# A change to a kernel

A Trainium2 kernel in raw Bass. Each change is traced through the code before it is run; then its result is given, and at the end why.

## The inputs

From the reference program:

~~~python
kernel_name = 'mk_xattn_seq_d1_seqx_r2_59d396'
~~~

The reference program's inputs, by name, type and shape:

~~~text
x: float32 [16, 100, 640]
ctx_768: float32 [16, 722, 384]
L0_xattn_Wq: float32 [640, 640]
L0_xattn_Wk: float32 [384, 640]
L0_xattn_Wv: float32 [384, 640]
L0_xattn_Wq_ca: float32 [4, 640]
L0_xattn_Wk_ca: float32 [384, 640]
L0_xattn_Wv_ca: float32 [384, 640]
L0_xattn_Wout: float32 [640, 640]
L0_xattn_b_out: float32 [640]
~~~

## The kernel

This version passes the check below. Parts that the changes do not touch are left out, as marked.

~~~python
from contextlib import ExitStack
import concourse.bass as bass
from concourse import mybir
F32 = mybir.dt.float32
F32R = mybir.dt.float32r
ALU = mybir.AluOpType
ACT = mybir.ActivationFunctionType
AX = mybir.AxisListType
B, S, H = 16, 100, 640
HEADS = 8
D = H // HEADS
C = 384
T = 4
KEYS = 722 - T
NT = B * S
R = HEADS * S
HT = HEADS * T
ST = 3 * HT
SCALE = float(D) ** -0.5
CT = C // 128
FT = H // 128
KT = 6
KP = (KEYS + KT - 1) // KT
KPAD = KT * KP
HALF = KPAD // 2
RH = R // 2
GT = 4 * S
STK = 3 * D // 2
EX = STK - D
SLOTS = 4
def pieces(f):
    found = []
    for h in range(HEADS):
        lo, hi = max(128 * f, D * h), min(128 * (f + 1), D * (h + 1))
        if lo < hi:
            found.append((h, lo - D * h, lo - 128 * f, hi - lo))
# ... lines 37 to 47 left out
def wait_apart(eng, sem, value, passed):
    eng.wait_ge(sem, value)
    eng.sem_inc(passed, 1)
def products(a, b):
    return ((a[0], b[0]), (a[0], b[1]), (a[1], b[0]))
def build(nc, x, xT, encT, encN, caT, asel, Wq, WqT, Wk, Wv, WqcaBD, Wkca, Wvca, Wout, bout, out):
    q_d = nc.dram_tensor("q_split", [2, H, NT], F32R).ap()
    g_d = nc.dram_tensor("g_split", [2, HT, NT], F32R).ap()
    v2_d = nc.dram_tensor("v2_split", [2, B, T, H], F32R).ap()
    m_d = nc.dram_tensor("m_split", [2, B, D, HEADS * HT], F32R).ap()
    hs_d = nc.dram_tensor("hs_all", [H, NT], F32).ap()
    with ExitStack() as keep:
        Wv_s = [keep.enter_context(nc.sbuf_tensor(f"Wv_{p}", [128, CT, H], F32R)) for p in "hl"]
        ident = keep.enter_context(nc.sbuf_tensor("ident", [128, 128], F32))
        headmask = keep.enter_context(nc.sbuf_tensor("headmask", [ST, HEADS], F32))
        wk_keep = keep.enter_context(nc.sbuf_tensor("Wk_keep", [128, 2 * CT * H], F32R))
        eT_keep = keep.enter_context(nc.sbuf_tensor("encT_keep", [128, 2 * CT * KEYS], F32R))
        Wk_s = [wk_keep[:, p * CT * H:(p + 1) * CT * H].rearrange("p (c n) -> p c n", c=CT) for p in range(2)]
        Wo_s = [t[:, 0:FT * H].rearrange("p (c n) -> p c n", c=FT) for t in (wk_keep, eT_keep)]
        prepare_weights(nc, Wk_s, Wv_s, ident, headmask, caT, WqT, Wk, Wv, Wkca, Wvca, v2_d, m_d)
        project_queries(nc, xT, Wq, WqcaBD, q_d, g_d)
        attend(nc, Wk_s, Wv_s, Wo_s, eT_keep, ident, headmask, x, encT, encN, asel, Wout, q_d, g_d, v2_d, m_d, hs_d)
        project_out(nc, Wo_s, x, bout, hs_d, out)
def prepare_weights(nc, Wk_s, Wv_s, ident, headmask, caT, WqT, Wk, Wv, Wkca, Wvca, v2_d, m_d):
    with ExitStack() as ctx:
        def sb(name, shape, dt=F32):
            return ctx.enter_context(nc.sbuf_tensor(name, shape, dt))
        def sem(name):
            return ctx.enter_context(nc.semaphore(name))
        shapes = {
            "caT": ([128, CT, B * T], caT.rearrange("(c p) n -> p c n", p=128)),
            "Wkca": ([128, CT, H], Wkca.rearrange("(c p) n -> p c n", p=128)),
            "WqT": ([D, HEADS, H], WqT.rearrange("(h d) n -> d h n", d=D)),
            "Wvca": ([128, CT, H], Wvca.rearrange("(c p) n -> p c n", p=128)),
            "Wk": ([128, CT, H], Wk.rearrange("(c p) n -> p c n", p=128)),
            "Wv": ([128, CT, H], Wv.rearrange("(c p) n -> p c n", p=128)),
# ... lines 84 to 87 left out
        raws = [sb(f"raw{j}", [128, size]) for j in range(RING)]
        split = {}
        for n in order:
            s = shapes[n][0]
            if n == "Wv":
                split[n] = [w[:, :, :] for w in Wv_s]
            elif n == "Wk":
                split[n] = Wk_s
            else:
                split[n] = [sb(f"{n}_{p}", s, F32R)[:, :, :] for p in "hl"]
        k2T = [sb(f"k2T_{p}", [D, HEADS, B * T], F32R) for p in "hl"]
        v2 = [sb(f"v2_{p}", [B * T, H], F32R) for p in "hl"]
        M = [sb(f"M_{p}", [D, B, HEADS, HT], F32R) for p in "hl"]
# ... lines 101 to 112 left out
        with nc.Block() as block:
# ... lines 114 to 145 left out
            def ps_m(h1):
                return psum[h1 % 4][0:D, :].rearrange("d (h b t) -> d h b t", h=HEADS, b=B)
            @block.scalar
            def _(act):
                def high(k):
                    n = order[k]
                    act.wait_ge(s_raw[k % RING], 16 * (k // RING + 1))
                    nc.scalar.activation(split[n][0], rawview(n), ACT.Copy).then_inc(s_hi, 1)
# ... lines 154 to 156 left out
                nc.scalar.activation(k2T[0][:, :, :], psum[0][0:D, :].rearrange("d (h n) -> d h n", h=HEADS),
                                     ACT.Copy, scale=SCALE).then_inc(s_k2hi, 1)
                high(3)
                for j in range(2):
                    act.wait_ge(s_v2, j + 1)
                    nc.scalar.activation(v2[0][:, j * 320:(j + 1) * 320], psum[2 + j][0:B * T, 0:320],
                                         ACT.Copy).then_inc(s_v2hi, 1)
                for k in range(4, len(order)):
                    high(k)
                for h1 in range(HEADS):
                    act.wait_ge(s_m, h1 + 1)
                    nc.scalar.activation(m_view(0, h1), ps_m(h1), ACT.Copy).then_inc(s_mhi, 1)
            @block.vector
            def _(dve):
                def low(k):
                    n = order[k]
                    dve.wait_ge(s_hi, k + 1)
                    nc.vector.tensor_tensor(split[n][1], rawview(n), split[n][0], ALU.subtract).then_inc(s_lo, 1)
# ... lines 175 to 177 left out
                nc.vector.scalar_tensor_tensor(out=k2T[1][:, :, :].rearrange("d h n -> d (h n)"), in0=psum[0][0:D, :],
# ... lines 179 to 192 left out
            def _(pe):
                pe.wait_ge(s_lo, order.index("Wkca") + 1)
                for h in range(HEADS):
                    n = 0
                    for c in range(CT):
                        for w, a in products(split["Wkca"], split["caT"]):
                            mm = pe.matmul(psum[0][0:D, h * B * T:(h + 1) * B * T], w[:, c, h * D:(h + 1) * D],
                                           a[:, c, :], start=(n == 0), stop=(n == 3 * CT - 1))
# ... lines 201 to 203 left out
                for j in range(2):
                    n = 0
                    for c in range(CT):
                        for a, w in products(split["caT"], split["Wvca"]):
                            mm = pe.matmul(psum[2 + j][0:B * T, 0:320], a[:, c, :], w[:, c, j * 320:(j + 1) * 320],
                                           start=(n == 0), stop=(n == 3 * CT - 1))
# ... lines 210 to 213 left out
                for h1 in range(HEADS):
                    if h1 >= 4:
                        pe.wait_ge(s_mlo, h1 - 3)
                    for h in range(HEADS):
                        for n, (w, k) in enumerate(products(split["WqT"], k2T)):
                            mm = pe.matmul(psum[h1 % 4][0:D, h * B * T:(h + 1) * B * T],
                                           w[:, h, h1 * D:(h1 + 1) * D], k[:, h, :], start=(n == 0), stop=(n == 2))
                    mm.then_inc(s_m, 1)
def project_queries(nc, xT, Wq, WqcaBD, q_d, g_d):
    with ExitStack() as ctx:
        def sb(name, shape, dt=F32):
            return ctx.enter_context(nc.sbuf_tensor(name, shape, dt))
# ... lines 226 to 228 left out
        wraw, graw = sb("wq_raw", [128, FT, H]), sb("wg_raw", [128, FT, HT])
        wq = [sb(f"wq_{p}", [128, FT, H], F32R) for p in "hl"]
        wg = [sb(f"wg_{p}", [128, FT, HT], F32R) for p in "hl"]
        xraw = sb("xT_raw", [128, FT, GT])
        xs = [sb(f"xT_{p}", [128, FT, GT], F32R) for p in "hl"]
        qs = [sb(f"q_{p}", [128, FT, GT], F32R) for p in "hl"]
        gs = [sb(f"g_{p}", [HT, GT], F32R) for p in "hl"]
# ... lines 236 to 242 left out
        with nc.Block() as block:
# ... lines 244 to 261 left out
            def _(act):
                act.wait_ge(s_w, 32)
                nc.scalar.activation(wq[0][:, :, :], wraw[:, :, :], ACT.Copy).then_inc(s_whi, 1)
                nc.scalar.activation(wg[0][:, :, :], graw[:, :, :], ACT.Copy).then_inc(s_whi, 1)
                def group(g, first):
# ... lines 267 to 269 left out
                    for c in range(FT):
                        nc.scalar.activation(xs[0][:, c, :], xraw[:, c, :], ACT.Copy).then_inc(s_xhi, 1)
                    if not first:
                        act.wait_ge(s_qst, 16 * STORES * g)
                    for j in range(FT):
                        act.wait_ge(s_q, NP * g + j + 1)
                        nc.scalar.activation(qs[0][:, j, :], ps[j][:, 0:GT], ACT.Copy, scale=SCALE).then_inc(s_qhi, 1)
                    act.wait_ge(s_q, NP * g + NP)
                    nc.scalar.activation(gs[0][:, :], ps[FT][0:HT, 0:GT], ACT.Copy, scale=SCALE).then_inc(s_qhi, 1)
# ... lines 279 to 310 left out
                            for a, b in products(w, xs):
                                mm = pe.matmul(ps[j][0:M, 0:GT], a, b[:, c, :], start=(n == 0), stop=(n == 3 * FT - 1))
                                n += 1
                        mm.then_inc(s_q, 1)
                group(0, True)
                with pe.Fori(1, GROUPS) as g:
                    group(g, False)
def attend(nc, Wk_s, Wv_s, Wo_s, eT_keep, ident, headmask, x, encT, encN, asel, Wout, q_d, g_d, v2_d, m_d, hs_d):
    with ExitStack() as ctx:
        def sb(name, shape, dt=F32):
            return ctx.enter_context(nc.sbuf_tensor(name, shape, dt))
        def pair(name, shape):
            return [sb(f"{name}_{p}", shape, F32R) for p in "hl"]
        def sem(name):
            return ctx.enter_context(nc.semaphore(name))
# ... lines 326 to 334 stand in the diff
        kst = sb("kstack", [STK, 2, SLOTS, KEYS], F32R)
        P = [sb(f"probs{j}", [S, KPAD]) for j in range(PRING)]
# ... lines 337 to 343 stand in the diff
        g = sb("g_in", [ST, S], F32R)
        gbd = sb("gbd", [ST, HEADS, S], F32R)
        v2 = sb("v2bd", [ST, H], F32R)
        Ms = pair("Min", [D, HEADS, HT])
        P1 = sb("P1", [S, HEADS, S])
        P1T = pair("P1T", [S, HEADS, S])
        P2 = sb("P2", [S, HEADS, T])
        P2x3 = sb("P2x3", [S, 3, HEADS, T])
        P2T = sb("P2T", [ST, S], F32R)
        st1 = sb("st1", [S, 3, HEADS])
        st2 = sb("st2", [S, 3, HEADS])
        hs1T = [UT[p][0:D, 1:3, :] for p in range(2)]
# ... lines 356 to 362 stand in the diff
            c2max c2sub c2sum c2inv c2norm p2lo ready wohi wolo passed_sp passed_pool
            encThi encT encNhi encN gbd ahi a xhi xlo v2bd""".split()
        s = {n: sem("s_" + n) for n in names}
        s_lift = [sem(f"s_lift{f}") for f in range(FT)]
        score_slot = [0, 1, 0, 0, 0, 1, 0, 0]
        k_slot = [1, 1, 0, 1, 1]
        def tile_in(h):
            return psS[score_slot[h]][0:S, :, 0:HALF]
        def without_overlap(t, n):
            whole = t[0:n, :, :]
            w = KEYS // 2
            step = list(list(d) for d in whole.ap)
            return bass.AP(whole.tensor, whole.offset, [step[0], [512 + HALF - w, 2], [1, w]])
        def wo_part(k):
# ... lines 377 to 383 stand in the diff
            @block.sync
            def _(sp):
                def free(name, n, first):
                    if not first:
                        wait_apart(sp, s[name], n, s["passed_sp"])
                def load_q(b, first=False):
                    free("scores", HEADS * b, first)
                    for p in range(2):
                        q3 = q_d[p].rearrange("(h d) n -> d h n", d=D)[:, :, bass.ds(b * S, S)]
# ... lines 393 to 401 stand in the diff
                    free("gbd", b, first)
                    for k, p in enumerate((0, 1, 0)):
                        sp.dma_start(raw(g[k * HT:(k + 1) * HT, :]), raw(g_d[p][:, bass.ds(b * S, S)]))\
                          .then_inc(s["gin"], 16)
                    free("a", b, first)
                    sp.dma_start(ar[:, :], asel[bass.ds(b, 1)].rearrange("o p j -> (o p) j")).then_inc(s["ain"], 16)
                    free("xlo", b, first)
                    sp.dma_start(xr[:, :], x[bass.ds(b, 1)].rearrange("o p j -> (o p) j")).then_inc(s["xin"], 16)
                def load_m(b, first=False):
                    free("b2c", b, first)
# ... lines 412 to 419 stand in the diff
                    wait_apart(sp, s["klo"], FT * b + f + 1, s["passed_sp"])
                    for h, r0, a0, n in pieces(f):
                        if h not in heads:
                            continue
                        if h >= SLOTS or not first:
                            wait_apart(sp, s["scores"], HEADS * b + h + 1 - SLOTS, s["passed_sp"])
                        j = h % SLOTS
                        high = kT[f % 2][0][a0:a0 + n, :].rearrange("p (o k) -> p o k", o=1)
                        sp.dma_start(raw(kst[r0:r0 + n, :, j, :]), raw(high.to_broadcast([n, 2, KEYS])))\
                          .then_inc(s_lift[f], 16)
                        for p, r, m in low_pieces(r0, n):
                            sp.dma_start(raw(kst[D + r - EX * p:D + r - EX * p + m, p, j, :]),
                                         raw(kT[f % 2][1][a0 + r - r0:a0 + r - r0 + m, :])).then_inc(s_lift[f], 16)
                def load_v2(b):
                    for k, p in enumerate((0, 0, 1)):
                        src = v2_d[p][bass.ds(b, 1)].to_broadcast([HEADS, T, H])
                        sp.dma_start(raw(v2[k * HT:(k + 1) * HT, :]), raw(src)).then_inc(s["v2in"], 16)
# ... lines 437 to 444 stand in the diff
                lift(0, 0, first=True)
                lift(0, 1, first=True)
# ... lines 447 to 459 stand in the diff
                        wait_apart(sp, s["hsp"], 2 * i, s["passed_sp"])
                    load_v2(i)
                    if not first:
                        store_hs(i - 1, 1)
                    if not last:
                        lift(i + 1, 0)
                        load_m(i + 1)
                        load_q(i + 1)
                        lift(i + 1, 1)
                        lift(i + 1, 2, heads=(3,))
                batch(0, first=True)
                with sp.Fori(1, B - 1) as i:
# ... lines 472 to 480 stand in the diff
            @block.gpsimd
            def _(pool):
                def second(b, first=False):
                    pool.wait_ge(s["gin"], 48 * b + 48)
                    if not first:
                        pool.wait_ge(s["b2s"], 2 * b)
                    nc.gpsimd.tensor_tensor(
                        gbd[:, :, :], g[:, :].rearrange("p (o j) -> p o j", o=1).to_broadcast([ST, HEADS, S]),
                        headmask[:, :].rearrange("p (h o) -> p h o", o=1).to_broadcast([ST, HEADS, S]),
                        ALU.mult).then_inc(s["gbd"], 1)
                    pool.wait_ge(s["gbd"], b + 1)
                    wait_apart(pool, s["ain"], 16 * b + 16, s["passed_pool"])
                    nc.gpsimd.tensor_copy(As[:, :], ar[:, :]).then_inc(s["ahi"], 1)
                    pool.wait_ge(s["ahi"], b + 1)
                    low = slice(2 * HT, ST)
                    nc.gpsimd.tensor_tensor(As[low, :], ar[low, :], As[low, :], ALU.subtract).then_inc(s["a"], 1)
                    pool.wait_ge(s["a"], b + 1)
                    wait_apart(pool, s["xin"], 16 * b + 16, s["passed_pool"])
# ... lines 499 to 504 left out
                def encT_low(b):
                    for c in range(PARTS):
                        pool.wait_ge(s["encThi"], PARTS * b + c + 1)
                        nc.gpsimd.tensor_tensor(eT[1][:, c, :], rawT[:, c, :], eT[0][:, c, :],
                                                ALU.subtract).then_inc(s["encT"], 1)
                        pool.wait_ge(s["encT"], PARTS * b + c + 1)
                def enc_low(b):
                    for c in range(PARTS):
                        ks = slice(c * KQ, (c + 1) * KQ)
                        pool.wait_ge(s["encNhi"], PARTS * b + c + 1)
                        nc.gpsimd.tensor_tensor(eN[1][:, ks, :], rawN[:, ks, :], eN[0][:, ks, :],
                                                ALU.subtract).then_inc(s["encN"], 1)
                        pool.wait_ge(s["encN"], PARTS * b + c + 1)
                def spread_v2(b):
                    pool.wait_ge(s["v2in"], 48 * b + 48)
                    v = v2[:, :].rearrange("p (h d) -> p h d", h=HEADS)
                    nc.gpsimd.tensor_tensor(
                        v, v, headmask[:, :].rearrange("p (h o) -> p h o", o=1).to_broadcast([ST, HEADS, D]),
# ... lines 523 to 534 left out
            def _(pe):
                def scores(i, h):
                    if h == 0:
                        pe.wait_ge(s["qin"], 64 * i + 64)
                        pe.wait_ge(s["klo"], FT * i + 3)
                    if h == 1:
                        pe.wait_ge(s["klo"], FT * i + 2)
                    before = {2: 0, 3: 2, 4: 3, 6: 4, 7: 6}
                    if h in before:
                        pe.wait_ge(s["exp"], HEADS * i + before[h] + 1)
                    if h == 5:
                        pe.wait_ge(s["klo"], FT * i + 5)
                    for f in range(FT):
                        if h in [q[0] for q in pieces(f)]:
                            pe.wait_ge(s_lift[f], 16 * LIFTS[f] * (i + 1))
                    for half in range(2):
                        k0 = half * (KEYS - HALF)
                        for p in range(2):
                            mm = pe.matmul(psS[score_slot[h]][0:S, half, 0:HALF], qst[p][:, h, :],
                                           kst[:, p, h % SLOTS, k0:k0 + HALF], start=(p == 0), stop=(p == 1))
                    mm.then_inc(s["scores"], 1)
                def keys(b, f, first=False):
                    if f == 0:
                        pe.wait_ge(s["encT"], PARTS * (b + 1))
# ... lines 559 to 562 left out
                    if f == 2 and not first:
                        pe.wait_ge(s["exp"], HEADS * b)
                    if f == 3:
                        pe.wait_ge(s["exp"], HEADS * b + 2)
                    if f == 4:
                        pe.wait_ge(s["klo"], FT * b + 4)
                    for half in range(2):
                        k0 = half * (KEYS - HALF)
                        j = 0
                        for c in range(CT):
                            for w, e in products(Wk_s, eT):
                                mm = pe.matmul(psS[k_slot[f]][:, half, 0:HALF], w[:, c, f * 128:(f + 1) * 128],
                                               e[:, c, k0:k0 + HALF], start=(j == 0), stop=(j == 3 * CT - 1))
                                j += 1
                    mm.then_inc(s["kp"], 1)
                def turn(i, h, first=False):
# ... lines 579 to 586 stand in the diff
                    mm.then_inc(s["pt"], 1)
                def context(i, u, first=False):
                    half, c = divmod(u, CT)
                    if u == 0:
                        pe.wait_ge(s["encN"], PARTS * (i + 1))
                        pe.wait_ge(s["ptlo"], HEADS * i + 4)
                    if u == CT:
                        pe.wait_ge(s["ptlo"], HEADS * i + HEADS)
                    if u or not first:
                        pe.wait_ge(s["ulo"], 2 * CT * i + u)
                    j = 0
                    for k in range(KT):
                        for e, a in products(eN, PT):
                            mm = pe.matmul(psB[:, 1, 0:RH], e[:, k, c * 128:(c + 1) * 128],
                                           a[:, k, half * RH:(half + 1) * RH], start=(j == 0), stop=(j == 3 * KT - 1))
                            j += 1
                    mm.then_inc(s["u"], 1)
                def values(i, half, last=False):
                    pe.wait_ge(s["ulo"], 2 * CT * i + CT * (half + 1))
# ... lines 606 to 612 stand in the diff
                        hh = slice((4 * half + h) * D, (4 * half + h + 1) * D)
                        o = psT[0:D, half, h * S:(h + 1) * S]
                        j = 0
                        for c in range(CT):
                            for w, a in products(Wv_s, UT):
                                pe.matmul(o, w[:, c, hh], a[:, c, h * S:(h + 1) * S], start=(j == 0), stop=False)
                                j += 1
                        mm = pe.matmul(o, v2[:, hh], P2T[:, :], start=False, stop=True)
                    mm.then_inc(s["hsp"], 1)
                def b2_scores(i, half, first=False):
                    if half == 0:
                        pe.wait_ge(s["gbd"], i + 1)
                        pe.wait_ge(s["a"], i + 1)
                        if not first:
                            pe.wait_ge(s["p2lo"], i)
                    else:
                        pe.wait_ge(s["b2sub"], 2 * i + 1)
                    pe.matmul(psB[0:S, 0, 0:RH], As[:, :],
# ... lines 631 to 640 left out
                def b2_values(i, half):
# ... lines 642 to 646 left out
                    for h in range(4):
                        hh = 4 * half + h
                        for j, (w, a) in enumerate(products(xs, P1T)):
                            mm = pe.matmul(psB[0:D, 0, h * S:(h + 1) * S],
                                           w[:, hh * D:(hh + 1) * D], a[:, hh, :], start=(j == 0), stop=(j == 2))
# ... lines 652 to 664 left out
                                 ident[0:S, 0:S]).then_inc(s["b2t2"], 1)
                def batch(i, first=False, last=False):
                    if not first:
                        context(i - 1, 3)
                        values(i - 1, 0)
                    turn(i, 0, first)
                    scores(i, 2)
                    keys(i, 3)
                    b2_scores(i, 0, first)
                    if not first:
                        context(i - 1, 4)
                    turn(i, 1)
                    scores(i, 3)
                    b2_scores(i, 1)
                    keys(i, 4)
                    turn(i, 2)
# ... lines 681 to 694 stand in the diff
                    turn(i, 5)
                    scores(i, 7)
                    b2_values(i, 1)
                    context(i, 0, first)
                    if not last:
                        keys(i + 1, 1)
                    turn(i, 6)
                    b2_scores2(i)
                    context(i, 1)
                    if not last:
                        keys(i + 1, 2)
                    turn(i, 7)
                    b2_turn2(i)
                    context(i, 2)
                    if not last:
                        scores(i + 1, 0)
                        scores(i + 1, 1)
                for f in range(3):
                    keys(0, f, first=True)
                scores(0, 0)
                scores(0, 1)
# ... lines 716 to 718 left out
                batch(B - 1, last=True)
# ... lines 720 to 723 left out
                values(B - 1, 1, last=True)
            @block.scalar
            def _(act):
                def expo(i, h, first=False):
                    act.wait_ge(s["negmax"], HEADS * i + h + 1)
                    if h >= PRING:
                        act.wait_ge(s["pt"], HEADS * i + h + 1 - PRING)
                    elif h < 2 and not first:
                        act.wait_ge(s["pt"], HEADS * i - 1 + h)
                    nc.scalar.activation(halves(P[h % PRING][:, 0:KEYS]), without_overlap(psS[score_slot[h]], S),
                                         ACT.Exp, bias=negmax[:, h:h + 1],
                                         accum_out=total[:, h:h + 1]).then_inc(s["exp"], 1)
                def pt_high(i, h):
                    act.wait_ge(s["pt"], HEADS * i + h + 1)
                    nc.scalar.activation(
                        PT[0][:, :, h * S:(h + 1) * S].rearrange("p (a k) n -> p a k n", a=2),
                        psT[0:KP, :, 0:3 * S].rearrange("p a (k n) -> p a k n", k=3), ACT.Copy).then_inc(s["pthi"], 1)
                def k_high(b, f, first=False):
# ... lines 742 to 745 left out
                        act.wait_ge(s_lift[4 - f], 16 * LIFTS[4 - f] * b)
                    nc.scalar.activation(halves(kT[f % 2][0][:, :]), without_overlap(psS[k_slot[f]], 128),
                                         ACT.Copy).then_inc(s["khi"], 1)
                def encT_high(b, c):
                    if c == 0:
                        act.wait_ge(s["rawT"], 16 * b + 16)
                    nc.scalar.activation(eT[0][:, c, :], rawT[:, c, :], ACT.Copy).then_inc(s["encThi"], 1)
                def enc_high(b, c):
                    if c == 0:
                        act.wait_ge(s["rawN"], 16 * b + 16)
                    ks = slice(c * KQ, (c + 1) * KQ)
                    nc.scalar.activation(eN[0][:, ks, :], rawN[:, ks, :], ACT.Copy).then_inc(s["encNhi"], 1)
                def u_high(i, u):
                    act.wait_ge(s["u"], 2 * CT * i + u + 1)
                    if u == CT:
                        act.wait_ge(s["hsp"], 2 * i + 1)
# ... lines 762 to 769 stand in the diff
                def b2_pt_high(i, half):
                    act.wait_ge(s["b2t"], 2 * i + half + 1)
                    nc.scalar.activation(P1T[0][:, 4 * half:4 * half + 4, :].rearrange("p h j -> p (h j)"),
                                         psB[0:S, 0, 0:RH], ACT.Copy).then_inc(s["p1hi"], 1)
                def b2_hs_high(i, half):
                    act.wait_ge(s["b2pv"], 2 * i + half + 1)
                    nc.scalar.activation(hs1T[0][:, half, :], psB[0:D, 0, 0:RH], ACT.Copy).then_inc(s["hs1hi"], 1)
                def b2_exp2(i):
                    act.wait_ge(s["c2sub"], i + 1)
                    nc.scalar.activation(P2[:, :, :], P2[:, :, :], ACT.Exp).then_inc(s["b2exp2"], 1)
                def b2_pt2_high(i):
# ... lines 781 to 787 stand in the diff
                        u_high(i - 1, 3)
                        hs_out(i - 1, 0)
                    pt_high(i, 0)
                    expo(i, 2)
                    k_high(i, 3)
                    if not first:
                        u_high(i - 1, 4)
                    pt_high(i, 1)
# ... lines 796 to 828 stand in the diff
                    pt_high(i, 6)
                    b2_exp2(i)
                    u_high(i, 1)
                    if not last:
                        k_high(i + 1, 2)
                    pt_high(i, 7)
                    b2_pt2_high(i)
                    u_high(i, 2)
                    if not last:
                        expo(i + 1, 0)
                        expo(i + 1, 1)
                nc.scalar.activation(st2[:, 2, :], ident[0:S, 0:HEADS], ACT.Copy).then_inc(s["hsout"], 1)
                for c in range(PARTS):
                    encT_high(0, c)
                for f in range(3):
                    k_high(0, f, first=True)
                expo(0, 0, first=True)
                expo(0, 1, first=True)
# ... lines 847 to 849 left out
                batch(B - 1, last=True)
# ... lines 851 to 858 left out
            def _(dve):
                def rowmax(i, h):
                    dve.wait_ge(s["scores"], HEADS * i + h + 1)
                    nc.vector.tensor_reduce(negmax[:, h:h + 1], tile_in(h), AX.XY, ALU.max,
                                            negate=True).then_inc(s["negmax"], 1)
                def norm(i, h):
# ... lines 865 to 867 left out
                    nc.vector.tensor_scalar(P[h % PRING][:, 0:KEYS], P[h % PRING][:, 0:KEYS], inv[:, h:h + 1],
                                            None, ALU.mult).then_inc(s["norm"], 1)
                def pt_low(i, h):
                    dve.wait_ge(s["pthi"], HEADS * i + h + 1)
                    o = [PT[p][:, :, h * S:(h + 1) * S].rearrange("p (a k) n -> p a k n", a=2) for p in range(2)]
                    nc.vector.tensor_tensor(
                        o[1], psT[0:KP, :, 0:3 * S].rearrange("p a (k n) -> p a k n", k=3), o[0],
                        ALU.subtract).then_inc(s["ptlo"], 1)
# ... lines 876 to 879 left out
                def u_low(i, u):
                    dve.wait_ge(s["uhi"], 2 * CT * i + u + 1)
                    nc.vector.tensor_tensor(UT[1][:, u % CT, :], psB[:, 1, 0:RH], UT[0][:, u % CT, :],
                                            ALU.subtract).then_inc(s["ulo"], 1)
                def b2_less_max(i, half):
                    dve.wait_ge(s["b2s"], 2 * i + half + 1)
                    v = psB[0:S, 0, 0:RH].rearrange("p (h j) -> p h j", h=4)
# ... lines 887 to 892 left out
                def b2_norm(i):
                    dve.wait_ge(s["b2exp"], i + 1)
                    nc.vector.tensor_reduce(st1[:, 1, :], P1[:, :, :], AX.X, ALU.add).then_inc(s["b2sum"], 1)
                    dve.wait_ge(s["b2sum"], i + 1)
                    nc.vector.reciprocal(st1[:, 2, :], st1[:, 1, :]).then_inc(s["b2inv"], 1)
                    dve.wait_ge(s["b2inv"], i + 1)
                    nc.vector.tensor_tensor(
                        P1[:, :, :], P1[:, :, :],
                        st1[:, 2, :].rearrange("p (h o) -> p h o", o=1).to_broadcast([S, HEADS, S]),
                        ALU.mult).then_inc(s["b2norm"], 1)
                def b2_pt_low(i, half):
                    dve.wait_ge(s["p1hi"], 2 * i + half + 1)
                    o = [P1T[p][:, 4 * half:4 * half + 4, :].rearrange("p h j -> p (h j)") for p in range(2)]
                    nc.vector.tensor_tensor(o[1], psB[0:S, 0, 0:RH], o[0], ALU.subtract).then_inc(s["p1lo"], 1)
                def b2_hs_low(i, half):
                    dve.wait_ge(s["hs1hi"], 2 * i + half + 1)
                    nc.vector.tensor_tensor(hs1T[1][:, half, :], psB[0:D, 0, 0:RH], hs1T[0][:, half, :],
# ... lines 910 to 933 left out
                def wo_low(k):
                    dve.wait_ge(s["wohi"], k + 1)
                    nc.vector.tensor_tensor(Wo_s[1][:, wo_part(k), :], wo_raw(k), Wo_s[0][:, wo_part(k), :],
                                            ALU.subtract).then_inc(s["wolo"], 1)
                def batch(i, first=False, last=False):
                    norm(i, 0)
                    if not first:
                        u_low(i - 1, 3)
                    norm(i, 1)
                    pt_low(i, 0)
                    rowmax(i, 2)
                    k_low(i, 3)
                    b2_less_max(i, 0)
                    if not first:
                        u_low(i - 1, 4)
                    norm(i, 2)
                    pt_low(i, 1)
                    rowmax(i, 3)
# ... lines 952 to 970 stand in the diff
                        k_low(i + 1, 0)
                    pt_low(i, 5)
                    rowmax(i, 7)
                    b2_hs_low(i, 1)
                    norm(i, 7)
                    u_low(i, 0)
                    if not last:
                        k_low(i + 1, 1)
                    pt_low(i, 6)
                    b2_less_max2(i)
                    u_low(i, 1)
                    b2_norm2(i)
                    if not last:
                        k_low(i + 1, 2)
                    pt_low(i, 7)
                    b2_pt2_low(i)
                    u_low(i, 2)
                    if not last:
                        rowmax(i + 1, 0)
                        rowmax(i + 1, 1)
                for j in range(PRING):
                    nc.vector.memset(P[j][:, KEYS:KPAD], 0.0).then_inc(s["hs" if j == 0 else "ready"], 1)
                for f in range(3):
                    k_low(0, f)
                rowmax(0, 0)
                rowmax(0, 1)
# ... lines 997 to 999 left out
                batch(B - 1, last=True)
                wo_low(0)
                u_low(B - 1, 3)
                u_low(B - 1, 4)
                u_low(B - 1, 5)
                wo_low(1)
def project_out(nc, wo, x, bout, hs_d, out):
    with ExitStack() as ctx:
        def sb(name, shape, dt=F32):
            return ctx.enter_context(nc.sbuf_tensor(name, shape, dt))
# ... lines 1010 to 1012 left out
        HW = H // 2
        hsr = [sb(f"hsT_raw{j}", [128, FT, 128]) for j in range(2)]
        hsT = [[sb(f"hsT{j}_{p}", [128, FT, 128], F32R) for p in "hl"] for j in range(2)]
        xin = [sb(f"x_in{j}", [128, H]) for j in range(2)]
        res = [sb(f"res{j}", [128, H]) for j in range(2)]
        bias = sb("bias", [128, H])
# ... lines 1019 to 1023 left out
        with nc.Block() as block:
            @block.sync
            def _(sp):
# ... lines 1027 to 1032 left out
                sp.dma_start(bias[:, :], bout.rearrange("(o n) -> o n", o=1).to_broadcast([128, H])).then_inc(s_b, 16)
# ... lines 1034 to 1040 left out
            def _(act):
                def load_x(r, j, n=128):
                    act.dma_start(xin[j][0:n, :], x2[bass.ds((2 * r + j) * 128, n), :]).then_inc(s_x[j], 16)
                def high(r, j, n=128, first=False):
# ... lines 1045 to 1047 left out
                    nc.scalar.activation(hsT[j][0][:, :, 0:n], hsr[j][:, :, 0:n], ACT.Copy).then_inc(s_hi, 1)
# ... lines 1049 to 1088 left out
            def _(dve):
# ... lines 1090 to 1093 left out
                def finish(r, j, n=128, first=False):
# ... lines 1095 to 1097 left out
                    v = [t[0:n, :].rearrange("p (a k) -> p a k", a=2) for t in (res[j], bias, xin[j])]
# ... lines 1099 to 1117 left out
def kernel(x, ctx_768, L0_xattn_Wq, L0_xattn_Wk, L0_xattn_Wv, L0_xattn_Wq_ca, L0_xattn_Wk_ca, L0_xattn_Wv_ca,
# ... lines 1119 to 1127 left out
    enc, ca = ctx[:, :KEYS], ctx[:, KEYS:]
    encN = _np.zeros((B, KPAD, C), x.dtype)
    encN[:, :KEYS] = enc
    picked = _np.linspace(0, C - 1, S).astype(_np.int64)
    wg = _np.zeros((H, HT), x.dtype)
    for h in range(HEADS):
        wg[h * D:(h + 1) * D, h * T:(h + 1) * T] = Wq_ca[:, h * D:(h + 1) * D].T
    laid = {
        "x": x,
        "xT": x.reshape(NT, H).T,
        "encT": enc.transpose(0, 2, 1),
        "encN": encN,
        "caT": ca.reshape(B * T, C).T,
# ... lines 1141 to 1157 left out
    args.append(nc.dram_tensor("out_0_dram", (B, S, H), F32, kind="ExternalOutput").ap())
# ... lines 1159 to 1161 left out
~~~

## The check

Each version is built for the chip and then run in the instruction-level simulator with its race detector on. The run must end, and the outputs must be finite and agree with the reference within bounds. A version can fail by a data race, a semaphore race, a deadlock, NaN or inf, wrong values, a read of memory that it has not written, or a refusal by the build. The simulator fills memory that was never written with NaN and refuses most reads of bytes that still belong to an earlier tile.

## Change 1, to the kernel above

~~~diff
--- before.py
+++ after.py
@@ -326,9 +326,9 @@
         PRING = 3
         PARTS = CT
         KQ = KT // PARTS
-        enc_raw = sb("enc_raw", [128, max(CT * KEYS, KT * C)])
-        rawT = enc_raw[:, 0:CT * KEYS].rearrange("p (c k) -> p c k", c=CT)
-        rawN = enc_raw[0:KP, 0:KT * C].rearrange("p (k c) -> p k c", k=KT)
+        encT_raw, enc_raw = sb("encT_raw", [128, CT * KEYS]), sb("enc_raw", [128, KT * C])
+        rawT = encT_raw[:, :].rearrange("p (c k) -> p c k", c=CT)
+        rawN = enc_raw[0:KP, :].rearrange("p (k c) -> p k c", k=KT)
         eT = [eT_keep[:, p * CT * KEYS:(p + 1) * CT * KEYS].rearrange("p (c k) -> p c k", c=CT) for p in range(2)]
         eN = pair("encN", [KP, KT, C])
         kT = [pair(f"kT{j}", [128, KEYS]) for j in range(2)]
@@ -337,7 +337,7 @@
         PT = pair("PT", [KP, KT, R])
         UT = pair("UT", [128, CT, RH])
         qst = pair("qstack", [STK, HEADS, S])
-        hs = sb("hs", [D, 2, RH])
+        hs = sb("hs", [D, RH])
         negmax, total, inv = sb("negmax", [S, HEADS]), sb("total", [S, HEADS]), sb("inv", [S, HEADS])
         xr, xs = sb("x_raw", [S, H]), pair("x", [S, H])
         ar, As = sb("a_raw", [ST, S]), sb("a", [ST, S], F32R)
@@ -356,7 +356,7 @@
         psS = [ctx.enter_context(nc.psum_tensor(f"psS{j}", [128, 2, 512], F32)) for j in range(2)]
         psT = ctx.enter_context(nc.psum_tensor("psT", [128, 2, 512], F32))
         psB = ctx.enter_context(nc.psum_tensor("psB", [128, 2, 512], F32))
-        names = """rawT rawN qin gin ain xin v2in min hsout woin
+        names = """rawT rawN qin gin ain xin v2in min hsout woin0 woin1
             scores pt u kp hsp b2s b2t b2pv b2c b2t2
             exp pthi uhi khi b2exp p1hi hs1hi b2exp2 p2hi
             negmax inv norm ptlo ulo klo hs b2max b2sub b2sum b2inv b2norm p1lo hs1lo
@@ -377,7 +377,7 @@
             return slice(0, 3) if k == 0 else slice(3, FT)
         def wo_raw(k):
             n = len(range(*wo_part(k).indices(FT)))
-            return enc_raw[:, 0:n * H].rearrange("p (c n) -> p c n", c=n)
+            return (encT_raw, enc_raw)[k][:, 0:n * H].rearrange("p (c n) -> p c n", c=n)
         def halves(ap):
             return ap.rearrange("p (a k) -> p a k", a=2)
         with nc.Block() as block:
@@ -393,9 +393,8 @@
                         sp.dma_start(raw(qst[p][0:D, :, :]), raw(q3)).then_inc(s["qin"], 16)
                         qh = q_d[0].rearrange("(h d) n -> d h n", d=D)[p * EX:(p + 1) * EX, :, bass.ds(b * S, S)]
                         sp.dma_start(raw(qst[p][D:STK, :, :]), raw(qh)).then_inc(s["qin"], 16)
-                def load_encT(b, split=None):
-                    if split:
-                        wait_apart(sp, s[split[0]], PARTS * split[1], s["passed_sp"])
+                def load_encT(b, first=False):
+                    free("encT", PARTS * b, first)
                     sp.dma_start(rawT[:, :, :], encT[bass.ds(b, 1)].rearrange("o (c p) k -> p (o c) k", p=128))\
                       .then_inc(s["rawT"], 16)
                 def load_second(b, first=False):
@@ -412,8 +411,8 @@
                     for p in range(2):
                         sp.dma_start(raw(Ms[p][:, :, :].rearrange("d a n -> d (a n)")),
                                      raw(m_d[p][bass.ds(b, 1)].rearrange("o d n -> (o d) n"))).then_inc(s["min"], 16)
-                def load_enc(b, last=False):
-                    wait_apart(sp, s["encN" if last else "encT"], PARTS * (b if last else b + 2), s["passed_sp"])
+                def load_enc(b, first=False):
+                    free("encN", PARTS * b, first)
                     sp.dma_start(rawN[:, :, :], encN[bass.ds(b, 1)].rearrange("o (k p) c -> p (o k) c", p=KP))\
                       .then_inc(s["rawN"], 16)
                 def lift(b, f, heads=range(HEADS), first=False):
@@ -437,8 +436,8 @@
                 def store_hs(b, half):
                     wait_apart(sp, s["hs"], 2 * b + half + 2, s["passed_sp"])
                     dst = hs_d.rearrange("(a h d) n -> a d h n", a=2, d=D)[half][:, :, bass.ds(b * S, S)]
-                    sp.dma_start(dst, hs[:, half, :].rearrange("d (h n) -> d h n", h=4)).then_inc(s["hsout"], 16)
-                load_encT(0)
+                    sp.dma_start(dst, hs[:, :].rearrange("d (h n) -> d h n", h=4)).then_inc(s["hsout"], 16)
+                load_encT(0, first=True)
                 load_second(0, first=True)
                 load_q(0, first=True)
                 load_m(0, first=True)
@@ -447,13 +446,13 @@
                 lift(0, 2, heads=(3,), first=True)
                 def batch(i, first=False, last=False):
                     if not last:
-                        load_encT(i + 1, ("encT", 1) if first else ("encN", i))
+                        load_encT(i + 1)
+                    load_enc(i, first)
                     lift(i, 2, heads=(4,))
+                    if not first:
+                        store_hs(i - 1, 0)
                     lift(i, 3)
                     lift(i, 4)
-                    if not first:
-                        store_hs(i - 1, 0)
-                    load_enc(i, last)
                     if not last:
                         load_second(i + 1)
                     if not first:
@@ -472,9 +471,9 @@
                     batch(i)
                 batch(B - 1, last=True)
                 for k in range(2):
-                    sp.wait_ge(s["encN" if k == 0 else "wolo"], PARTS * B if k == 0 else 1)
+                    sp.wait_ge(s["encN" if k else "encT"], PARTS * B)
                     sp.dma_start(wo_raw(k), Wout.rearrange("(c p) n -> p c n", p=128)[:, wo_part(k), :])\
-                      .then_inc(s["woin"], 16)
+                      .then_inc(s[f"woin{k}"], 16)
                 store_hs(B - 1, 0)
                 store_hs(B - 1, 1)
                 sp.wait_ge(s["hsout"], 1 + 16 * 2 * B)
@@ -579,8 +578,8 @@
                     pe.wait_ge(s["norm"], HEADS * i + h + 1)
                     if h:
                         pe.wait_ge(s["ptlo"], HEADS * i + h)
-                    if h in (0, 3) and not first:
-                        pe.wait_ge(s["hs"], 2 * i + (h == 3))
+                    if h in (0, 4) and not first:
+                        pe.wait_ge(s["hs"], 2 * i + (h == 4))
                     for k in range(KT):
                         mm = pe.transpose(psT[0:KP, k // 3, (k % 3) * S:(k % 3 + 1) * S],
                                           P[h % PRING][:, k * KP:(k + 1) * KP], ident[0:S, 0:S])
@@ -606,7 +605,7 @@
                     if half == 0:
                         pe.wait_ge(s["ptlo"], HEADS * i + HEADS)
                     elif not last:
-                        pe.wait_ge(s["ptlo"], HEADS * i + HEADS + 3)
+                        pe.wait_ge(s["ptlo"], HEADS * i + HEADS + 4)
                     if half == 0:
                         pe.wait_ge(s["v2bd"], i + 1)
                     for h in range(4):
@@ -681,14 +680,14 @@
                     scores(i, 4)
                     if not first:
                         context(i - 1, 5)
+                    scores(i, 5)
+                    turn(i, 3)
                     b2_turn(i, 0)
-                    scores(i, 5)
                     if not first:
                         values(i - 1, 1)
-                    turn(i, 3, first)
                     b2_turn(i, 1)
-                    turn(i, 4)
                     scores(i, 6)
+                    turn(i, 4, first)
                     b2_values(i, 0)
                     if not last:
                         keys(i + 1, 0)
@@ -762,8 +761,8 @@
                     nc.scalar.activation(UT[0][:, u % CT, :], psB[:, 1, 0:RH], ACT.Copy).then_inc(s["uhi"], 1)
                 def hs_out(i, half):
                     act.wait_ge(s["hsp"], 2 * i + half + 1)
-                    act.wait_ge(s["hsout"], 32 * i + 1)
-                    nc.scalar.activation(hs[:, half, :], psT[0:D, half, 0:RH], ACT.Copy).then_inc(s["hs"], 1)
+                    act.wait_ge(s["hsout"], 32 * i + 16 * half + 1)
+                    nc.scalar.activation(hs[:, :], psT[0:D, half, 0:RH], ACT.Copy).then_inc(s["hs"], 1)
                 def b2_exp(i):
                     act.wait_ge(s["b2sub"], 2 * i + 2)
                     nc.scalar.activation(P1[:, :, :], P1[:, :, :], ACT.Exp).then_inc(s["b2exp"], 1)
@@ -781,7 +780,7 @@
                     act.wait_ge(s["b2t2"], i + 1)
                     nc.scalar.activation(P2T[:, :], psB[0:ST, 0, 0:S], ACT.Copy).then_inc(s["p2hi"], 1)
                 def wo_high(k):
-                    act.wait_ge(s["woin"], 16 * (k + 1))
+                    act.wait_ge(s[f"woin{k}"], 16)
                     nc.scalar.activation(Wo_s[0][:, wo_part(k), :], wo_raw(k), ACT.Copy).then_inc(s["wohi"], 1)
                 def batch(i, first=False, last=False):
                     if not first:
@@ -796,33 +795,33 @@
                     expo(i, 3)
                     b2_exp(i)
                     k_high(i, 4)
+                    if not last:
+                        encT_high(i + 1, 0)
                     pt_high(i, 2)
                     if not last:
-                        encT_high(i + 1, 0)
+                        encT_high(i + 1, 1)
                     expo(i, 4)
+                    if not last:
+                        encT_high(i + 1, 2)
                     if not first:
                         u_high(i - 1, 5)
+                    expo(i, 5)
+                    enc_high(i, 0)
+                    pt_high(i, 3)
                     b2_pt_high(i, 0)
-                    if not last:
-                        encT_high(i + 1, 1)
-                    expo(i, 5)
                     if not first:
                         hs_out(i - 1, 1)
-                    if not last:
-                        encT_high(i + 1, 2)
-                    pt_high(i, 3)
                     b2_pt_high(i, 1)
+                    enc_high(i, 1)
+                    expo(i, 6)
                     pt_high(i, 4)
-                    expo(i, 6)
                     b2_hs_high(i, 0)
+                    enc_high(i, 2)
                     if not last:
                         k_high(i + 1, 0)
                     pt_high(i, 5)
-                    enc_high(i, 0)
                     expo(i, 7)
-                    enc_high(i, 1)
                     b2_hs_high(i, 1)
-                    enc_high(i, 2)
                     u_high(i, 0)
                     if not last:
                         k_high(i + 1, 1)
@@ -952,19 +951,19 @@
                     b2_less_max(i, 1)
                     k_low(i, 4)
                     norm(i, 3)
+                    b2_norm(i)
                     pt_low(i, 2)
                     rowmax(i, 4)
-                    b2_norm(i)
+                    if not first:
+                        u_low(i - 1, 5)
                     norm(i, 4)
-                    if not first:
-                        u_low(i - 1, 5)
-                    b2_pt_low(i, 0)
                     rowmax(i, 5)
                     pt_low(i, 3)
+                    b2_pt_low(i, 0)
                     norm(i, 5)
                     b2_pt_low(i, 1)
+                    rowmax(i, 6)
                     pt_low(i, 4)
-                    rowmax(i, 6)
                     b2_hs_low(i, 0)
                     norm(i, 6)
                     if not last:
~~~

### Trace

1. Hunks in order.
 - Raw buffers: `enc_raw` (2304 fp32) held both encoder layouts; now `encT_raw` is [128, 2154] and `enc_raw` [128, 2304].
 - `hs` goes from [D, 2, RH] to [D, RH].
 - `woin` becomes `woin0`, `woin1`; `wo_raw(k)` picks one buffer per k.
 - `load_encT` waits `encT`; `load_enc` waits `encN` and moves to the batch top; `store_hs(i-1, 0)` moves up before `lift(i, 3)`.
 - The tail `Wout` loads wait `encT`, then `encN`; the `wolo` wait goes.
 - `turn`: the `hs` wait moves from h=3 to h=4; `values(.,1)` waits `ptlo` +4 instead of +3.
 - PE, ACT and DVE batch orders change; `hs_out` waits for `32 * i + 16 * half + 1`.

2. Does it fit in SBUF? Bytes per partition:
 - Kept: Wv 15360, ident 512, headmask 32, wk_keep 15360, eT_keep 17232; 48496.
 - Attend: raw 8616+9216, encN 18432, kT 11488, kstack 22976, P 8640, PT 38400, UT 9600, qst 6400, hs 1600, three small 96, x 7680, a 800, g 400, gbd 3200, v2 2560, M 2048, P1 3200, P1T 6400, P2 family 912, st 192; 162856.
 - Total 211352. The Trainium skill gives about 208 KiB usable, which leaves about 1,500 bytes. Rounding to 32 bytes adds about 140. It fits, narrowly; with the old two-half `hs` it would not have fitted.

3. Is the raw data overwritten early? `load_encT(i + 1)` does `free("encT", PARTS * b)` with b=i+1: for i=0 it waits 3, for i=14 it waits 45. The Pool subtraction that increments `encT` reads `rawT` and itself waits `encThi`, so both readers are finished. `load_enc(i)` waits `encN` 3i: none at i=0 (fresh buffer), 3 at i=1, 45 at i=15. Each buffer now has one load per wait cycle, and ACT waits `rawT` or `rawN` 16b+16.

4. Are `eT` and `eN` rewritten under a matmul? `encT_high(i+1, 0)` now directly follows `k_high(i, 4)`. The opening lines of `k_high` are not printed, but its activation reads the PSUM result of `keys(i, 4)`, the last reader of `eT`, and that call already preceded the old position too. `enc_high(i, 0)` follows `u_high(i-1, 5)`, which waits `u` 6i, so `context(i-1, 5)` has finished with `eN`.

5. Does the single `hs` buffer hold? `hs` starts at 1 from a memset and `hsout` at 1 from an activation. For i=0: `hs_out(0,0)` waits 1 and makes `hs` 2; `store_hs(0,0)` waits 2 and brings `hsout` to 17; `hs_out(0,1)` waits 17; `store_hs(0,1)` waits `hs` 3 and gives 33; `hs_out(1,0)` waits 33. For i=15 the waits are 481 and 497, and SP ends at 513. No two stores are in flight together, so the full increment means landed data.

6. Can that chain lock? In batch i, SP reaches `store_hs(i-1, 0)` after `load_encT`, `load_enc` and `lift(i, 2, heads=(4,))`, which needs `klo` 5i+3 and `scores` 8i+1, both met by the end of batch i-1. ACT does `hs_out(i-1, 0)` near its batch top. Hence `hs_out(i-1, 1)` finds its store issued. At the end, SP waits only `encT` 48 and `encN` 48, both from batch 15 or earlier, before `store_hs(B-1, 0)`.

7. Does `psT` clash? `turn` writes both banks; `values(i-1, 1)` writes bank 1. It now follows `turn(i, 3)` and waits `ptlo` 8(i-1)+8+4 = 8i+4, the increment of `pt_low(i, 3)`. Then `turn(i, 4, first)` waits `hs` 2i+1, which is 1 plus 2i copies, through `hs_out(i-1, 1)`. At i=1 that is 3. At i=0 `first` skips it and no `values` runs.

8. Do the three queues make progress in the middle of a batch?
 - PE `scores(i,4)` needs `exp` 8i+4 and lifts 2 and 3; lift 3 needs at most `scores` 8i+3. DVE `rowmax 4` follows, then ACT `expo 4`.
 - PE `context(i-1,5)` needs `ulo` 6i-1 from `u_low 4`. ACT `u_high 5` then feeds DVE `u_low 5`.
 - PE `scores(i,5)` needs `klo` 5i+5, which `k_low 4` has given. DVE `rowmax 5`, ACT `expo 5` (pt 8i+3), `enc_high 0`.
 - PE `turn 3` needs norm 3 and `ptlo` 8i+3, both earlier in DVE. ACT `pt_high 3`, DVE `pt_low 3`.
 - `b2_turn 0` reads P1 after `b2_norm`, now earlier on DVE. ACT `b2_pt_high 0`, DVE `b2_pt_low 0`.
 - PE `values(i-1,1)`: `ulo` 6i and `ptlo` 8i+4 are met. ACT `hs_out` goes, then `b2_turn 1`, `b2_pt_high 1`, `b2_pt_low 1`.
 - PE `scores 6` needs `exp` 8i+5 and lift 4 (`scores` 8i+4): met. DVE `rowmax 6`, ACT `expo 6`, then PE `turn 4`, ACT `pt_high 4`, DVE `pt_low 4`.
 - `b2_values 0`, `keys(i+1,0)`, `turn 5`, `scores 7` follow in matching order. No cycle shows. The Pool batch list is not printed; ACT still gives encT before enc, and neither waits on Pool.

9. Do aliases suffer? `hs1T` is part of `UT`, which `values(i-1, 1)` reads; `b2_hs_high(i, 0)` stands after `hs_out(i-1, 1)`, which waits `hsp` 2i. `pt_high(i, 4)` starts the upper half of PT and stands after `u_high(i-1, 5)`. `expo(i, 5)` overwrites P[2] only after `pt` 8i+3.

10. Is the dropped `wolo` wait needed? `wo_raw(0)` uses 1920 of 2154 floats and `wo_raw(1)` 1280 of 2304, in different tensors, so loading part 1 cannot disturb part 0. Both writes come after the last encoder subtraction. Separate semaphores keep two DMAs in flight from filling one count, the hazard the skill warns of. Exact ACT tail order is unprinted, but its lines are unaltered.

11. Forecast: a pass is expected. The riskiest new access is `hs_out(i, 1)` into the single `hs`, closed by `act.wait_ge(s["hsout"], 32 * i + 16 * half + 1)`. Remaining doubt lies with the roughly 1.5 KiB SBUF margin and the unprinted Pool order.

Verdict before the run: it passes the check (chance of passing: 88 in 100).

### Result

The version passed the check.

## Why change 1 passed

A near version failed with a semaphore race:

~~~text
SemaphoreRace: Activation (I-3352) waits for semaphore $135 s_woin >= 16, which can be met by SP (I-1298) (incremented it to 16) and also by SP (I-1300) (incremented it to 32): on hardware the wait may pass after either.
~~~

From that version to this one:

~~~diff
--- before.py
+++ after.py
@@ -357,5 +357,5 @@
         psT = ctx.enter_context(nc.psum_tensor("psT", [128, 2, 512], F32))
         psB = ctx.enter_context(nc.psum_tensor("psB", [128, 2, 512], F32))
-        names = """rawT rawN qin gin ain xin v2in min hsout woin
+        names = """rawT rawN qin gin ain xin v2in min hsout woin0 woin1
             scores pt u kp hsp b2s b2t b2pv b2c b2t2
             exp pthi uhi khi b2exp p1hi hs1hi b2exp2 p2hi
@@ -474,5 +474,5 @@
                     sp.wait_ge(s["encN" if k else "encT"], PARTS * B)
                     sp.dma_start(wo_raw(k), Wout.rearrange("(c p) n -> p c n", p=128)[:, wo_part(k), :])\
-                      .then_inc(s["woin"], 16)
+                      .then_inc(s[f"woin{k}"], 16)
                 store_hs(B - 1, 0)
                 store_hs(B - 1, 1)
@@ -781,5 +781,5 @@
                     nc.scalar.activation(P2T[:, :], psB[0:ST, 0, 0:S], ACT.Copy).then_inc(s["p2hi"], 1)
                 def wo_high(k):
-                    act.wait_ge(s["woin"], 16 * (k + 1))
+                    act.wait_ge(s[f"woin{k}"], 16)
                     nc.scalar.activation(Wo_s[0][:, wo_part(k), :], wo_raw(k), ACT.Copy).then_inc(s["wohi"], 1)
                 def batch(i, first=False, last=False):
~~~

The easiest place to break is the tail load of `Wout`. In the starting kernel both parts used `enc_raw` and one `woin`. The second load first waited for `wolo` to reach 1, after ACT had passed its wait for 16 and DVE had finished part 0.

Change 1 gives the parts separate buffers and replaces the loads' `encN` and `wolo` waits by `encT` and `encN` waits, so both loads can be in flight.

In the near version both loads still increment `woin`. The message reports that ACT's `s_woin >= 16` can be met by I-1298, raising it to 16, or I-1300, raising it to 32. These are the two `Wout` loads.

Here `.then_inc(s[f"woin{k}"], 16)` and `act.wait_ge(s[f"woin{k}"], 16)` give each load its own count, so each wait has one producer.

The deciding rule comes from the message. The DMA page agrees: engines finish independently, so a later DMA's early increments can fill a shared count before the earlier data has landed. On a chip `wo_high(0)` could then read stale bytes (not run).

The trace in hindsight. The forecast was right. Step 10 decided it: two buffers, two waits, and "Separate semaphores keep two DMAs in flight from filling one count".

Step 8, "neither waits on Pool", is false through SP: the loads behind ACT's `rawT` and `rawN` waits use `free("encT", ...)` and `free("encN", ...)`, counts that Pool raises.

Step 10, "Both writes come after the last encoder subtraction", is false for part 0: it waits only for `encT` 48, so the last `encN` subtractions may still be pending. They touch the other buffer.

The space total recounts to 211352 and the `hs` chain to 481, 497 and 513. The pass settles the space doubt and the deadlock doubt for this build. Step 4's `k_high` wait, step 8's Pool order and `b2_turn`, and step 10's ACT tail rested on left-out lines; step 2's 32-byte rounding was a guess.

To carry over. When a change splits a buffer and drops the wait that kept two DMA loads apart, check whether both still increment one semaphore; loads that can be in flight together need one each where a wait counts only some of them.
